# A change to a kernel

A Trainium2 kernel in raw Bass. Each change is traced through the code before it is run; then its result is given, and at the end why.

## The inputs

The reference program's inputs, by name, type and shape:

~~~text
L0_attn_x: float32 [8, 512, 128]
L0_attn_W_in: float32 [4, 128, 776]
L0_attn_conv_w: float32 [4, 512, 4]
L0_attn_conv_b: float32 [4, 512]
L0_attn_dt_bias: float32 [4, 8]
L0_attn_A_log: float32 [4, 8]
L0_attn_D: float32 [4, 8]
L0_attn_gate_norm_w: float32 [4, 256]
L0_attn_W_out: float32 [4, 256, 128]
L0_attn_block_norm_w: float32 [4, 128]
L0_attn_final_norm_w: float32 [128]
L0_ffn_norm_weight: float32 [128]
L0_ffn_router_w: float32 [8, 128]
L0_ffn_sw1: float32 [128, 512]
L0_ffn_sb1: float32 [512]
L0_ffn_sw2: float32 [512, 128]
L0_ffn_sb2: float32 [128]
L0_ffn_ew1: float32 [8, 128, 512]
L0_ffn_eb1: float32 [8, 512]
L0_ffn_ew2: float32 [8, 512, 128]
L0_ffn_eb2: float32 [8, 128]
L0_c: float32 [8, 128]
L0_wmod: float32 [128, 768]
~~~

## The kernel

This version passes the check below. Parts that the changes do not touch are left out, as marked.

~~~python
import concourse.bass as bass
from concourse import mybir
from contextlib import ExitStack
F32 = mybir.dt.float32
BF16 = mybir.dt.bfloat16
F32R = mybir.dt.float32r
ACT = mybir.ActivationFunctionType
ALU = mybir.AluOpType
AX = mybir.AxisListType
P = 128
NB, L, DM = 8, 512, 128
NL, DI, NH, HD, DS = 4, 256, 8, 32, 128
CH = 128
NC = L // CH
NE, HE = 8, 512
STEPS = NL * NB
EXPLN = "natural_log_exp_and_others"
C_WDT, C_BNW, C_CW, C_CB, C_DTB, C_NA, C_D, C_GW = 0, 32, 33, 49, 53, 54, 55, 57
NPAR = 60
NX = NE + 1
HT = HE // P
F_B1, F_B2, F_NW, F_FW, F_RW = 0, NX * HT, NX * HT + NX, NX * HT + NX + 1, NX * HT + NX + 2
NPAR2 = F_RW + NE
K_ID, K_MASK, K_SEL, K_SELX = 0, 128, 640, 1664
K_SELD, K_M1, K_M2, K_EPS5, K_EPS8, K_TRI = 1920, 1952, 1953, 1954, 1955, 1956
NCST = K_TRI + 64
W_COL = [DI, DI + P, 2 * DI, 2 * DI + DS, 0, P]
X0, X1, TB, TC = 0, 1, 2, 3
SILU_TURN = [3, 4, 0, 5]
TURN_BANK = [4, 6, 7, 4]
def wait(eng, sem, value):
    if isinstance(value, int) and value <= 0:
        return
    eng.wait_ge(sem, value)
def build(nc, x, w_in, w_out, par, cst, c_t, wmod, par2, w1, w2, out):
    ctx = ExitStack()
    with ctx:
        scope = [ctx]
        def sb(name, cols, dt=F32, parts=P):
            return scope[0].enter_context(nc.sbuf_tensor(name, [parts, cols], dt))
        def sem(name):
            return ctx.enter_context(nc.semaphore(name))
        bank = [ctx.enter_context(nc.psum_tensor(f"bank{i}", [P, 512], F32)) for i in range(8)]
        h = sb("h", NB * L)
        xT = sb("xT", NB * L)
        PAR = sb("PAR", NL * NPAR)
        CST = sb("CST", NCST)
        MOD = sb("MOD", 48)
        ident = CST[:, K_ID:K_ID + P]
        eps5, eps8 = CST[:, K_EPS5:K_EPS5 + 1], CST[:, K_EPS8:K_EPS8 + 1]
        mean128 = sb("mean128", P)
        mean256 = sb("mean256", P)
        idb, onesb = sb("idb", P, BF16), sb("onesb", P, BF16)
        maskb = sb("maskb", 512, BF16)
        selb = sb("selb", 1024, BF16)
        selxb = sb("selxb", 256, BF16)
        ones_row = sb("ones_row", P)
        PAR2 = sb("PAR2", NPAR2)
        RAW = [sb(f"RAW{w}", NX * HE) for w in range(2)]
        scope[0] = ExitStack()
        xin = sb("xin", NB * L)
        bst, mv, rstd, lnv = sb("bst", 32 * 6), sb("mv", 64), sb("rstd", 32), sb("lnv", 32)
        cT, cS, wm = sb("cT", NB), sb("cS", NB), sb("wm", 6 * DM)
        gsg = sb("gsg", 16)
        scope[0].close()
        scope[0] = ctx
        nH, nL = sb("nH", 2 * L, F32R), sb("nL", 2 * L, F32R)
        sqf, lnf, rf, nT = sb("sqf", L), sb("lnf", L), sb("rf", L), sb("nT", L)
        pr, prx, rnk, pm, cmb, cr = [sb(n, 32) for n in ("pr", "prx", "rnk", "pm", "cmb", "cr")]
        cgt, ceq = sb("cgt", 256), sb("ceq", 256)
        csum = sb("csum", 4)
        C3 = sb("C3", P, BF16)
        CT = sb("CT", L, BF16, parts=32)
        B2 = sb("B2", NX)
        nb1 = sb("nb1", NX)
        gaf = sb("gaf", NB)
        scope[0] = ExitStack()
        stmp = sb("stmp", DI)
        nselb = sb("nselb", 1024, BF16)
        WA = [sb(f"WA{t}", P) for t in range(6)]
        WDT = sb("WDT", 32)
        WO_raw = sb("WO_raw", 2 * DM)
        sqh, lnm, rB, hn = sb("sqh", L), sb("lnm", L), sb("rB", L), sb("hn", L)
        cv = [sb(f"cv{t}", L) for t in range(4)]
        xbc = [sb(f"xbc{t}", L) for t in range(4)]
        zraw = [sb(f"zraw{t}", L) for t in range(2)]
        u, ax, ex, ln1 = sb("u", P), sb("ax", P), sb("ex", P), sb("ln1", P)
        dt_, dA, cum, r1, r2 = sb("dt_", P), sb("dA", P), sb("cum", P), sb("r1", P), sb("r2", P)
        p0, p1, p2 = sb("p0", P, BF16), sb("p1", P, BF16), sb("p2", P, BF16)
        ecs, wdec, spend = sb("ecs", P), sb("wdec", P), sb("spend", 32, BF16)
        P4 = sb("P4", L, BF16, parts=32)
        DTW, dec = sb("DTW", 2 * P + 32), sb("dec", 32)
        xtok = [sb(f"xtok{c}", 384) for c in range(NC)]
        dtx = [sb(f"dtx{c}", DI) for c in range(NC)]
        xw = [sb(f"xw{c}", DI) for c in range(NC - 1)]
        E = [sb(f"E{g}", 512) for g in range(2)]
        M = [sb(f"M{i}", 512) for i in range(4)]
        S = [None] + [sb(f"S{c}", DI) for c in range(1, NC)]
        E2 = [sb(f"E2_{t}", 384) for t in range(2)]
        zs = sb("zs", 2 * 2 * L)
        yt = [sb(f"yt{t}", L) for t in range(2)]
        ti = [sb(f"ti{t}", 384) for t in range(2)]
        WO = sb("WO", 2 * DM)
        y2 = [sb(f"y2_{t}", L) for t in range(2)]
        sqy = [sb(f"sqy{t}", L) for t in range(2)]
        lnY, rY, o_sb = sb("lnY", L), sb("rY", L), sb("o_sb", L)
        xn = sqy
        scope[0].close()
        scope[0] = ctx
        WH = [sb(f"WH{w}", NX * HE, F32R) for w in range(2)]
        WL = [sb(f"WL{w}", NX * HE, F32R) for w in range(2)]
        hr = [RAW[0][:, t * L:(t + 1) * L] for t in range(HT - 1)]
        hH = [sb(f"hH{t}", L, F32R) for t in range(HT)]
        hL = [sb(f"hL{t}", L, F32R) for t in range(HT)]
        es, eb, ec, acc, fo, ob = [RAW[1][:, t * L:(t + 1) * L] for t in range(6)]
        def prep_bank(n):
            return bank[0 if isinstance(n, int) and n == 0 else 7]
        s_x = [sem(f"x{q}_in") for q in range(4)]
        s_cst, s_par, s_mod = sem("cst_in"), sem("par_in"), sem("mod_in")
        const_v, const_p = sem("const_v"), sem("const_p")
        bn_v, rstd_a, xn_v, xt_mm, xt_ev = sem("bn_v"), sem("rstd_a"), sem("xn_v"), sem("xt_mm"), sem("xt_ev")
        xr_mm = sem("xr_mm")
        cs_a, mod_mm, mod_v = sem("cs_a"), sem("mod_mm"), sem("mod_v")
        wa = [sem(f"wa{t}") for t in range(6)]
        zc_a, dec_a = sem("zc_a"), sem("dec_a")
        tap_v = [sem(f"tap{t}_v") for t in range(4)]
        s_wo, p4_in = sem("wo_in"), sem("p4_in")
        wdt_a, hup, sqh_a, ms_mm, rb_a, hn_v = sem("wdt_a"), sem("hup"), sem("sqh_a"), sem("ms_mm"), sem("rb_a"), sem("hn_v")
        dt_mm, pj_mm, silu_a, dtc_v, dta_a, tr_mm = sem("dt_mm"), sem("pj_mm"), sem("silu_a"), sem("dtc_v"), sem("dta_a"), sem("tr_mm")
        g_mm, t_mm, t_ev, d_mm, e_a, m_v, y_mm = sem("g_mm"), sem("t_mm"), sem("t_ev"), sem("d_mm"), sem("e_a"), sem("m_v"), sem("y_mm")
        px_p, st_mm, s_v, e2_mm, e2_a, yi_mm = sem("px_p"), sem("st_mm"), sem("s_v"), sem("e2_mm"), sem("e2_a"), sem("yi_mm")
        fin_v, fin_p, wos_a = sem("fin_v"), sem("fin_p"), sem("wos_a")
        sq_a, ss_mm, ry_a, out_mm, o_v = sem("sq_a"), sem("ss_mm"), sem("ry_a"), sem("out_mm"), sem("o_v")
        s_ffw, s_out = sem("ffw_in"), sem("out_done")
# ... lines 135 to 139 left out
        def steps(eng, body):
            body(0, A=True, B=False, C=False, N=True)
            body(1, A=True, B=True, C=False, N=True)
            body(2, A=True, B=True, C=True, N=True)
            with eng.Fori(3, STEPS - 1) as k:
                body(k, A=True, B=True, C=True, N=True)
            body(STEPS - 1, A=True, B=True, C=True, N=False)
            body(STEPS, A=False, B=True, C=True, N=False)
            body(STEPS + 1, A=False, B=False, C=True, N=False)
        def blocks(eng, body):
            body(0, prep=True)
            body(1, prep=True)
            with eng.Fori(2, NB - 1) as b:
                body(b, prep=True)
            body(NB - 1, prep=False)
        block = ctx.enter_context(nc.Block())
        @block.sync
        def _(sp):
            def rows(src, at, n):
                return src[bass.ds(at, P * n)].rearrange("(p n) -> p n", n=n)
            def load_input(q):
                sp.dma_start(xin[:, q * 1024:(q + 1) * 1024].rearrange("p (n d) -> p n d", d=DM),
                             x[q * 1024:(q + 1) * 1024, :].rearrange("(n p) d -> p n d", p=P)).then_inc(s_x[q], 16)
            load_input(0)
            sp.dma_start(CST[:, :], cst).then_inc(s_cst, 16)
            sp.dma_start(cT[:, :], c_t).then_inc(s_mod, 16)
            sp.dma_start(wm[:, :], wmod).then_inc(s_mod, 16)
            for q in range(1, 4):
                load_input(q)
            sp.dma_start(PAR[:, :], par).then_inc(s_par, 16)
            for t in range(6):
                sp.dma_start(WA[t][:, :], rows(w_in, t * P * P, P)).then_inc(wa[t], 16)
            sp.dma_start(PAR2[:, :], par2).then_inc(s_ffw, 16)
            for w, src in enumerate((w1, w2)):
                sp.dma_start(RAW[w][:, :], src).then_inc(s_ffw, 16)
            def body(k, A, B, C, N):
                if B:
                    j = k - 1
                    at_j = sp.snap(j // NB * (2 * DM * P))
                    wait(sp, wos_a, 2 * j)
                    sp.dma_start(WO_raw[:, :], rows(w_out, at_j, 2 * DM)).then_inc(s_wo, 16)
                if N:
                    at = [sp.snap((k + 1) // NB * (6 * P * P) + t * P * P) for t in range(6)]
                for t in range(6):
                    if N:
                        wait(sp, pj_mm, 6 * k + t + 1)
                        sp.dma_start(WA[t][:, :], rows(w_in, at[t], P)).then_inc(wa[t], 16)
                if A:
                    if B:
                        wait(sp, d_mm, 8 * k)
                    wait(sp, dtc_v, 11 * k + 9)
                    for c in range(NC):
                        sp.dma_start(P4[:, c * CH:(c + 1) * CH], p2[32 * c:32 * c + 32, :]).then_inc(p4_in, 16)
            steps(sp, body)
            sp.wait_ge(s_ffw, 48)
            def store(b):
                first_row = sp.snap(b * L)
                sp.wait_ge(ob_a, b + 1)
                sp.dma_start(out[bass.ds(first_row, L), :].rearrange("(s p) d -> p s d", p=P),
                             ob.rearrange("p (s d) -> p s d", s=4)).then_inc(s_out, 16)
            store(0)
            with sp.Fori(1, NB) as b:
                store(b)
            sp.wait_ge(s_out, 16 * NB)
        @block.tensor
        def _(pe):
            mm = nc.tensor.matmul
            pe.wait_ge(cs_a, 1)
            pe.wait_ge(s_mod, 32)
            for i in range(6):
                ins = mm(bank[4][:, 8 * i:8 * i + 8], wm[:, i * DM:(i + 1) * DM], cS[:, :], start=True, stop=True)
            ins.then_inc(mod_mm, 1)
            pe.wait_ge(s_cst, 16)
            for q in range(4):
                pe.wait_ge(s_x[q], 16)
                for odd in range(2):
                    wait(pe, xt_ev, 2 * q + odd - 1)
                    for n in range(4):
                        at = ((2 * q + odd) * 4 + n) * P
                        ins = nc.tensor.transpose(bank[2 * odd + 1][:, n * P:(n + 1) * P], xin[:, at:at + P], ident)
                    ins.then_inc(xr_mm, 1)
            def turn_input(b, odd):
                wait(pe, xn_v, b + 1)
                wait(pe, hup, b - 1)
                for n in range(4):
                    ins = nc.tensor.transpose(bank[2 + 4 * odd][:, n * P:(n + 1) * P], xn[odd][:, n * P:(n + 1) * P], ident)
                ins.then_inc(xt_mm, 1)
            for b in range(4):
                turn_input(b, b % 2)
            pe.wait_ge(const_v, 2)
            pe.wait_ge(sqh_a, 1)
            mm(bank[0][:, :], mean128[:, :], sqh[:, :], start=True, stop=True).then_inc(ms_mm, 1)
# ... lines 232 to 234 left out
            def square_mean(n):
                wait(pe, pa, 11 * n + 1)
                wait(pe, pv, 25 * n)
                mm(prep_bank(n)[:, :], mean128[:, :], sqf[:, :], start=True, stop=True).then_inc(pm_mm, 1)
            def mean(n):
                wait(pe, pv, 25 * n + 2)
                wait(pe, pa, 11 * n + 2)
                wait(pe, ob_a, n - 1)
                mm(prep_bank(n)[:, :], mean128[:, :], xT[:, bass.ds(n * L, L)], start=True, stop=True).then_inc(pm_mm, 1)
            def variance(n):
                wait(pe, pa, 11 * n + 4)
                mm(prep_bank(n)[:, :], mean128[:, :], sqf[:, :], start=True, stop=True).then_inc(pm_mm, 1)
            def square_mean_2(n):
                wait(pe, pa, 11 * n + 7)
                mm(prep_bank(n)[:, :], mean128[:, :], sqf[:, :], start=True, stop=True).then_inc(pm_mm, 1)
            def logits(n):
                wait(pe, pv, 25 * n + 6)
                for c in range(4):
                    ins = mm(prep_bank(n)[:, 8 * c:8 * c + 8], nT[:, c * P:(c + 1) * P], PAR2[:, F_RW:F_RW + NE],
                             start=True, stop=True)
                ins.then_inc(pm_mm, 1)
            NEXT = {9: square_mean, 15: mean, 19: variance, 25: square_mean_2, 31: logits}
            prepare = list(NEXT.values())
            def body(k, A, B, C, N):
                j, i2 = k - 1, k - 2
                if B and not A:
# ... lines 261 to 264 left out
                    for e in range(NX):
                        ins = mm(bank[1][:, e:e + 1], RAW[1][:, e * HE + (HT - 1) * P:(e + 1) * HE],
                                 PAR2[:, F_B1 + HT * e + HT - 1:F_B1 + HT * e + HT], start=True, stop=True)
                    ins.then_inc(bc_mm, 1)
                if A:
                    wait(pe, hn_v, k + 1)
                    wait(pe, wdt_a, k + 1)
                    wait(pe, s_v, 5 * j - 2)
                    for c in range(NC):
                        ins = mm(bank[4][32 * c:32 * c + 32, 0:CH], WDT[:, :], hn[:, c * CH:(c + 1) * CH],
                                 start=True, stop=True, tile_position=(0, 32 * c))
                    ins.then_inc(dt_mm, 1)
                def project(t):
                    wait(pe, wa[t], 16 * (k + 1))
                    wait(pe, tap_v[t - 2], 4 * (k + 1))
                    mm(bank[t % 2][:, :], WA[t][:, :], hn[:, :], start=True, stop=True).then_inc(pj_mm, 1)
                def square_mean():
                    wait(pe, sq_a, 2 * (i2 + 1))
                    if B:
                        wait(pe, t_ev, 4 * j + 2)
                    else:
                        wait(pe, fin_v, 4 * (i2 + 1))
                    mm(bank[6][:, :], mean256[:, :], sqy[0][:, :], start=True, stop=False)
                    mm(bank[6][:, :], mean256[:, :], sqy[1][:, :], start=False, stop=True).then_inc(ss_mm, 1)
                def project_out():
                    wait(pe, wos_a, 2 * (i2 + 1))
                    if B:
                        wait(pe, t_ev, 4 * j + 3)
                    mm(bank[7][:, :], WO[:, 0:DM], y2[0][:, :], start=True, stop=False)
                    mm(bank[7][:, :], WO[:, DM:2 * DM], y2[1][:, :], start=False, stop=True).then_inc(out_mm, 1)
                def turn(c):
                    if c == 0:
                        if A:
                            wait(pe, dtc_v, 11 * k + 1)
                        else:
                            wait(pe, s_v, 5 * j - 2)
                    elif c == 1:
                        wait(pe, fin_v, 4 * j - 3)
                    elif c == 2:
                        wait(pe, fin_v, 4 * j - 2)
                    else:
                        wait(pe, t_ev, 4 * j + 1)
                    for n, t in enumerate((X0, X1, TB)):
                        ins = nc.tensor.transpose(bank[TURN_BANK[c]][:, n * P:(n + 1) * P],
                                                  xbc[t][:, c * CH:(c + 1) * CH], ident)
                    ins.then_inc(t_mm, 1)
                def decays(c):
                    for g in range(2):
                        i = 2 * c + g
                        if i >= 2:
                            wait(pe, e_a, 8 * j + i - 1)
                        else:
                            if i == 0:
                                wait(pe, p4_in, 64 * (j + 1))
                            wait(pe, fin_v, 4 * j - 1 + g)
                        dst = bank[2 + g]
                        pc = P4[:, c * CH:(c + 1) * CH]
                        mm(dst[:, :], idb[:, :], maskb[:, :], start=True, stop=False)
                        mm(dst[:, :], pc, nselb[0:32, g * 512:(g + 1) * 512], start=False, stop=False)
                        for n in range(4):
                            hh = 4 * g + n
                            ins = mm(dst[:, n * P:(n + 1) * P], selb[0:32, hh * P:(hh + 1) * P], pc,
                                     start=False, stop=(n == 3))
                        ins.then_inc(d_mm, 1)
                def within(c):
                    wait(pe, m_v, 8 * j + 2 * c + 2)
                    wait(pe, px_p, 7 * j + 2 * c + 1)
                    if c == 0 and C:
                        wait(pe, ry_a, 2 * i2 + 1)
                        wait(pe, o_v, i2 + 1)
                    elif c == 0:
                        wait(pe, t_ev, 4 * j + 3)
                    for hh in range(NH):
                        q = 32 * (hh % 4)
                        ins = mm(bank[6 + hh // 4][q:q + 32, c * CH:(c + 1) * CH], dtx[c][:, hh * HD:(hh + 1) * HD],
                                 M[2 * (c % 2) + hh // 4][:, (hh % 4) * CH:(hh % 4 + 1) * CH], start=True, stop=True,
                                 tile_position=(0, q))
                    ins.then_inc(y_mm, 1)
                if B:
                    decays(0)
                    wait(pe, silu_a, 6 * j + 6)
                    wait(pe, s_v, 5 * j)
                    for c in range(NC):
                        cs = slice(c * CH, (c + 1) * CH)
                        ins = mm(bank[5][:, cs], xbc[TB][:, cs], xbc[TC][:, cs], start=True, stop=True)
                    ins.then_inc(g_mm, 1)
                    for c in range(3):
                        turn(c)
                if B:
                    decays(1)
                if A:
                    project(2)
                if B:
                    turn(3)
                def rows_of_heads(t):
                    if t == 0:
                        wait(pe, t_ev, 4 * j + 4)
                    else:
                        wait(pe, e2_a, 2 * j + 1)
                    mm(bank[4][:, 128:512], selxb[0:32, t * P:(t + 1) * P], P4[:, 128:512],
                       start=True, stop=True).then_inc(e2_mm, 1)
                if C and not B:
                    wait(pe, b2_v, 2)
                    wait(pe, pa, 11)
                    wait(pe, fin_v, 4 * STEPS)
                    network(0, 0, prep=True)
                if C:
                    square_mean()
# ... lines 373 to 378 left out
                if B:
                    decays(2)
                    rows_of_heads(0)
                    within(0)
                if A:
                    project(4)
                if B:
                    rows_of_heads(1)
                    decays(3)
                if B and not A:
                    prepare[3](0)
# ... lines 390 to 408 left out
                if B:
# ... lines 410 to 413 left out
                    mm(bank[4][:, DI:2 * DI], xtok[1][:, 256:384], xw[1][:, :], start=True, stop=True).then_inc(st_mm, 1)
                    wait(pe, m_v, 8 * j + 8)
                    wait(pe, px_p, 7 * j + 6)
                    mm(bank[5][:, 0:DI], xtok[2][:, 256:384], xw[2][:, :], start=True, stop=True).then_inc(st_mm, 1)
# ... lines 418 to 424 left out
                if B:
                    wait(pe, s_v, 5 * j + 5)
                    for t in range(2):
                        wait(pe, e_a, 8 * j + 7 + t)
                        for c in range(1, NC):
                            cs = slice(c * CH, (c + 1) * CH)
                            ins = mm(bank[2 + t][:, cs], S[c][:, t * P:(t + 1) * P], xbc[TC][:, cs], start=True, stop=True)
                        ins.then_inc(yi_mm, 1)
                if B and not A:
                    prepare[4](0)
            def project_early(n, t):
                wait(pe, wa[t], 16 * (n + 1))
                wait(pe, hn_v, n + 1)
                mm(bank[t][:, :], WA[t][:, :], hn[:, :], start=True, stop=True).then_inc(pj_mm, 1)
# ... lines 439 to 441 left out
            project_early(0, 1)
            pe.wait_ge(const_v, 9)
            pe.wait_ge(hup, NB)
            def turn_weights(n):
                wait(pe, pv, 25 * n + 24)
                for c in range(4):
                    ins = nc.tensor.transpose(bank[7][:, :].bitcast(BF16)[0:32, c * P:(c + 1) * P],
                                              C3[:, 32 * c:32 * c + 32], idb[:, :])
                ins.then_inc(pm_mm, 1)
            OWN = {5: turn_weights}
            def network(b, e, prep):
# ... lines 453 to 456 left out
                for t in range(HT):
# ... lines 458 to 468 left out
                    nl = nL[:, bass.ds((b % 2) * L, L)]
                    mm(bank[t][:, :], WH[0][:, w], nh, start=True, stop=False)
                    mm(bank[t][:, :], WL[0][:, w], nh, start=False, stop=False)
                    mm(bank[t][:, :], WH[0][:, w], nl, start=False, stop=True).then_inc(u_mm, 1)
                    if down:
                        down_product(q - 1, ep, t, first)
# ... lines 475 to 486 left out
                if down and ep > 0:
                    wait(pe, ec_v, b * NE - 1 if e == 0 else b * NE + ep - 1)
                    if ep == 1:
                        wait(pe, pv, 25 * b + 25)
                    mm(bank[6][:, :], selb[0:32, (ep - 1) * P:ep * P], CT[:, :],
                       start=True, stop=True).then_inc(cb_mm, 1)
            def body_ff(b, prep):
                for e in range(1 if isinstance(b, int) and b == 0 else 0, NX):
                    network(b, e, prep)
            def down_product(q, e, t, first):
# ... lines 497 to 504 left out
                w = slice(e * HE + t * P, e * HE + (t + 1) * P)
                dst = bank[4 + e % 2]
                mm(dst[:, :], WH[1][:, w], hH[t][:, :], start=(t == 0), stop=False)
                mm(dst[:, :], WL[1][:, w], hH[t][:, :], start=False, stop=False)
                wait(pe, lo_v, HT * q + t + 1)
                mm(dst[:, :], WH[1][:, w], hL[t][:, :], start=False, stop=(t == HT - 1)).then_inc(dn_mm, 1)
            def turn_out(b):
                wait(pe, fo_v, b + 1)
                for c in range(4):
                    ins = nc.tensor.transpose(bank[7][:, c * P:(c + 1) * P], fo[:, c * P:(c + 1) * P], ident)
                ins.then_inc(ft_mm, 1)
            steps(pe, body)
            blocks(pe, body_ff)
            for t in range(HT):
                down_product(NB * NX - 1, NX - 1, t, False)
            wait(pe, ec_v, NB * NE - 1)
            mm(bank[6][:, :], selb[0:32, (NE - 1) * P:NE * P], CT[:, :],
               start=True, stop=True).then_inc(cb_mm, 1)
            turn_out(NB - 1)
        @block.scalar
        def _(act):
# ... lines 526 to 533 left out
            def take_input(first, last):
                with act.Fori(first, last) as i:
                    for odd in range(2):
                        b = 2 * i + odd
                        act.wait_ge(xr_mm, b + 1)
                        f(xT[:, bass.ds(act.snap(b * L), L)], bank[2 * odd + 1][:, :], ACT.Copy).then_inc(xt_ev, 1)
# ... lines 540 to 545 left out
            def modulate_input(b, odd):
                act.wait_ge(xt_mm, b + 1)
                f(h[:, bass.ds(act.snap(b * L), L)], bank[2 + 4 * odd][:, :], ACT.Identity, scale=MOD[:, bass.ds(b + 8, 1)],
                  bias=MOD[:, bass.ds(b, 1)]).then_inc(hup, 1)
            def norm_square(n):
                wait(act, dt_mm, n)
                f(WDT[:, :], PAR[:, bass.ds(n // NB * NPAR + C_WDT, 32)], ACT.Copy).then_inc(wdt_a, 1)
                wait(act, hup, n + 1)
                wait(act, ms_mm, n)
                f(sqh[:, :], h[:, bass.ds(n % NB * L, L)], ACT.Square).then_inc(sqh_a, 1)
            def norm_log(n):
                wait(act, ms_mm, n + 1)
                f(lnm[:, :], bank[0][:, :], ACT.Ln, bias=eps5).then_inc(rb_a, 1)
            def norm_root(n):
                wait(act, rb_a, 2 * n + 1)
                wait(act, hn_v, n)
                f(rB[:, :], lnm[:, :], ACT.Exp, scale=-0.5).then_inc(rb_a, 1)
# ... lines 563 to 572 left out
            def split(e):
                for w in range(2):
                    cs = slice(e * HE, (e + 1) * HE)
                    f(WH[w][:, cs], RAW[w][:, cs], ACT.Copy).then_inc(wh_a, 1)
            def root(n, count, eps):
                f(lnf[:, :], prep_bank(n)[:, :], ACT.Ln, bias=eps).then_inc(pa, 1)
                wait(act, pa, 11 * n + count)
                f(rf[:, :], lnf[:, :], ACT.Exp, scale=-0.5).then_inc(pa, 1)
            def square_h(n):
                if isinstance(n, int) and n == 0:
                    wait(act, hup, NB + STEPS - NB + 1)
                f(sqf[:, :], h[:, bass.ds(n * L, L)], ACT.Square).then_inc(pa, 1)
            def root_h(n):
                wait(act, pm_mm, 6 * n + 1)
                root(n, 2, eps5)
            def square_x(n):
                wait(act, pv, 25 * n + 3)
                f(sqf[:, :], nT[:, :], ACT.Square).then_inc(pa, 1)
            def root_x(n):
                wait(act, pm_mm, 6 * n + 3)
                root(n, 5, eps5)
            def square_m(n):
                wait(act, pv, 25 * n + 5)
                f(sqf[:, :], nT[:, :], ACT.Square).then_inc(pa, 1)
            def root_m(n):
                wait(act, pm_mm, 6 * n + 4)
                root(n, 8, eps8)
            def halve(n):
                wait(act, pv, 25 * n + 6)
                f(nH[:, bass.ds((n % 2) * L, L)], nT[:, :], ACT.Copy).then_inc(pa, 1)
            def exp_logits(n):
                wait(act, pm_mm, 6 * n + 5)
                f(pr[:, :], prep_bank(n)[:, 0:32], ACT.Exp, scale=-1.0).then_inc(pa, 1)
            NEXT = {2: square_h, 9: root_h, 17: square_x, 20: root_x, 23: square_m, 26: root_m, 29: halve, 32: exp_logits}
            prepare = list(NEXT.values())
            def body(k, A, B, C, N):
                j, i2 = k - 1, k - 2
                def decay_exp(i):
                    wait(act, d_mm, 8 * j + i + 1)
                    wait(act, m_v, 8 * j + i - 1)
                    f(E[i % 2][:, :], bank[2 + i % 2][:, :], ACT.Exp).then_inc(e_a, 1)
                def row_exp(t):
                    wait(act, e2_mm, 2 * j + 1 + t)
                    if t == 0:
                        wait(act, fin_v, 4 * j)
                    f(E2[t][:, :], bank[4][:, 128:512], ACT.Exp).then_inc(e2_a, 1)
                def tap(t):
                    wait(act, pj_mm, 6 * k + t + 1)
                    wait(act, silu_a, 6 * (k - 1) + SILU_TURN[t] + 1)
                    f(cv[t][:, :], bank[t % 2][:, :], ACT.Identity, scale=PAR[:, bass.ds(pk + C_CW + 4 * t + 3, 1)],
                      bias=PAR[:, bass.ds(pk + C_CB + t, 1)]).then_inc(tap_v[t], 1)
                def turned(c):
                    wait(act, t_mm, 4 * j + c + 1)
                    if c == 0:
                        wait(act, px_p, 7 * j)
                        wait(act, st_mm, 2 * j)
                    f(xtok[c][:, :], bank[TURN_BANK[c]][:, 0:384], ACT.Copy).then_inc(t_ev, 1)
                nc.scalar.preload_act_table_set(EXPLN)
                if not B and C:
                    act.wait_ge(s_ffw, 48)
                    wait(act, fin_v, 4 * STEPS)
                    split(0)
                    split(1)
# ... lines 636 to 681 left out
                if A:
                    wait(act, dtc_v, 11 * k + 4)
                    f(ecs[:, :], cum[:, :], ACT.Exp, scale=-1.0, bias=cum[:, CH - 1:CH]).then_inc(dta_a, 1)
                if N:
                    norm_square(k + 1)
# ... lines 687 to 727 left out
                if A:
                    def silu(t):
                        wait(act, tap_v[t], 4 * (k + 1))
                        if t == TB:
                            wait(act, t_mm, 4 * k)
                        elif t == TC:
                            wait(act, yi_mm, 2 * k)
                        else:
                            wait(act, fin_v, 4 * (k - 1) + 1 + t)
                        f(xbc[t][:, :], cv[t][:, :], ACT.Silu).then_inc(silu_a, 1)
                    silu(TB)
# ... lines 739 to 746 left out
            def finish(q, e):
                wait(act, dn_mm, HT * (q + 1))
                f(es if e == 0 else eb, bank[4 + e % 2][:, :], ACT.Identity, bias=B2[:, e:e + 1]).then_inc(eo_a, 1)
# ... lines 750 to 775 left out
            def body_ff(b, prep):
                for e in range(1 if isinstance(b, int) and b == 0 else 0, NX):
                    network(b, e, prep)
            def copy_out(b):
                wait(act, ft_mm, b + 1)
                wait(act, s_out, 16 * b)
                f(ob, bank[7][:, :], ACT.Copy).then_inc(ob_a, 1)
# ... lines 783 to 791 left out
        def _(dve):
            tt, ts, stt = nc.vector.tensor_tensor, nc.vector.tensor_scalar, nc.vector.scalar_tensor_tensor
            cp = nc.vector.tensor_copy
            nc.vector.memset(mean128[:, :], 1.0 / DM).then_inc(const_v, 1)
            nc.vector.memset(mean256[:, :], 1.0 / DI).then_inc(const_v, 1)
            nc.vector.memset(ones_row[:, :], 1.0).then_inc(const_v, 1)
            nc.vector.memset(onesb[:, :], 1.0).then_inc(const_v, 1)
            for n in range(32):
                if n % 8 == 0:
# ... lines 801 to 806 left out
            dve.wait_ge(rstd_a, 1)
            cp(MOD[:, :], bank[4][:, 0:48]).then_inc(mod_v, 1)
            ts(PAR[:, :].rearrange("p (l n) -> p l n", n=NPAR)[:, :, C_NA],
               PAR[:, :].rearrange("p (l n) -> p l n", n=NPAR)[:, :, C_NA], -1.0, None, ALU.mult).then_inc(const_p, 1)
# ... lines 811 to 823 left out
            def normalise(b, odd):
                xb = xin[:, bass.ds(b * L, L)]
                wait(dve, xt_mm, b - 1)
                for n in range(4):
                    ins = ts(xn[odd][:, n * P:(n + 1) * P], xb[:, n * P:(n + 1) * P], mv[:, bass.ds(b * 8 + 2 * n, 1)],
                             rstd[:, bass.ds(b * 4 + n, 1)], ALU.subtract, ALU.mult)
                ins.then_inc(xn_v, 1)
            normalise(0, 0)
            normalise(1, 1)
            with dve.Fori(1, NB // 2) as i:
                normalise(2 * i, 0)
                normalise(2 * i + 1, 1)
            def v(ins, n=0, own=None):
                ins.then_inc(pv, 1)
                if own:
                    wait(dve, pv, 25 * n + own)
            def four(t):
                return t[:, :].rearrange("p (s e) -> p s e", s=4)
            def pairs(t):
                return t[:, :].rearrange("p (s e f) -> p s e f", s=4, e=NE)
            def add_mamba(n):
                xb = xT[:, bass.ds(n * L, L)]
                wait(dve, pa, 11 * n + 3)
                wait(dve, pv, 25 * n - 18)
                v(stt(out=nT[:, :], in0=h[:, bass.ds(n * L, L)], scalar=gaf[:, bass.ds(n, 1)], in1=rf[:, :],
                      op0=ALU.mult, op1=ALU.mult), n, 1)
                v(tt(xb, nT[:, :], xb, ALU.add), n, 2)
            def centre(n):
                wait(dve, pm_mm, 6 * n + 2)
                v(tt(nT[:, :], xT[:, bass.ds(n * L, L)], prep_bank(n)[:, :], ALU.subtract))
            def modulate(n):
                wait(dve, pa, 11 * n + 6)
                v(tt(nT[:, :], nT[:, :], rf[:, :], ALU.mult), n, 4)
                v(ts(nT[:, :], nT[:, :], MOD[:, bass.ds(n + 32, 1)], MOD[:, bass.ds(n + 24, 1)], ALU.mult, ALU.add))
            def scale(n):
                wait(dve, pa, 11 * n + 9)
                v(stt(out=nT[:, :], in0=nT[:, :], scalar=PAR2[:, F_NW:F_NW + 1], in1=rf[:, :], op0=ALU.mult, op1=ALU.mult))
            def halve(n):
                par = bass.ds((n % 2) * L, L)
                wait(dve, pa, 11 * n + 10)
                v(tt(nL[:, par], nT[:, :], nH[:, par].bitcast(F32), ALU.subtract))
            def sigmoid(n):
                wait(dve, pa, 11 * n + 11)
                v(ts(prx[:, :], pr[:, :], 1.0, None, ALU.add), n, 8)
                v(nc.vector.reciprocal(pm[:, :], prx[:, :]), n, 9)
            def rank(n):
                inner, outer = four(pm).unsqueeze(2).to_broadcast([P, 4, NE, NE]), four(pm).unsqueeze(3).to_broadcast([P, 4, NE, NE])
                tri = CST[:, K_TRI:K_TRI + 64].rearrange("p (e f) -> p e f", e=NE).unsqueeze(1).to_broadcast([P, 4, NE, NE])
                v(tt(pairs(cgt), inner, outer, ALU.is_gt))
                v(tt(pairs(ceq), inner, outer, ALU.is_equal), n, 11)
                v(tt(pairs(ceq), pairs(ceq), tri, ALU.mult), n, 12)
            def split(e):
                cs = slice(e * HE, (e + 1) * HE)
                wait(dve, wh_a, 2 * e + 1)
                tt(WL[0][:, cs], RAW[0][:, cs], WH[0][:, cs].bitcast(F32), ALU.subtract).then_inc(wl_v, 1)
            NEXT = {10: add_mamba, 16: centre, 21: modulate, 28: scale, 30: halve, 33: sigmoid, 34: rank}
            prepare = list(NEXT.values())
            def gate_and_bias():
                dve.wait_ge(s_ffw, 48)
                tt(gaf[:, :], MOD[:, 16:24], PAR2[:, F_FW:F_FW + 1].to_broadcast([P, NB]), ALU.mult).then_inc(c3_v, 1)
                nc.vector.memset(C3[:, :], 0.0).then_inc(c3_v, 1)
                b1_last = PAR2[:, F_B1:F_B1 + NX * HT].rearrange("p (e t) -> p e t", t=HT)[:, :, HT - 1]
                ts(nb1[:, :], b1_last, -1.0, None, ALU.mult).then_inc(b2_v, 1)
                dve.wait_ge(c3_v, 2)
            def second_bias():
                dve.wait_ge(bc_mm, 1)
                tt(B2[:, :], bank[1][:, 0:NX], PAR2[:, F_B2:F_B2 + NX], ALU.add).then_inc(b2_v, 1)
            def body(k, A, B, C, N):
                j, i2 = k - 1, k - 2
                if B and not A:
                    second_bias()
                if A:
                    pk = dve.snap(k // NB * NPAR)
                def step_size():
                    wait(dve, dt_mm, k + 1)
                    ts(u[:, :], bank[4][:, 0:CH], PAR[:, bass.ds(pk + C_DTB, 1)], None, ALU.add).then_inc(dtc_v, 1)
                def tap(t, s):
                    cw = pk + C_CW + 4 * t
                    src = bank[t % 2]
                    if s == 0:
                        wait(dve, pj_mm, 6 * k + t + 1)
                        wait(dve, silu_a, 6 * (k - 1) + SILU_TURN[t] + 1)
                        ts(cv[t][:, :], src[:, :], PAR[:, bass.ds(cw + 3, 1)], PAR[:, bass.ds(pk + C_CB + t, 1)],
                           ALU.mult, ALU.add).then_inc(tap_v[t], 1)
                    else:
                        wait(dve, tap_v[t], 4 * k + s)
                        stt(out=cv[t][:, s:L], in0=src[:, 0:L - s], scalar=PAR[:, bass.ds(cw + 3 - s, 1)],
                            in1=cv[t][:, s:L], op0=ALU.mult, op1=ALU.add).then_inc(tap_v[t], 1)
                def apply_decay(i):
                    c = i // 2
                    wait(dve, e_a, 8 * j + i + 1)
                    if i == 0:
                        wait(dve, g_mm, j + 1)
                    wait(dve, y_mm, 4 * j + c - 1)
                    tt(M[i % 4][:, :].rearrange("p (n t) -> p n t", n=4),
                       E[i % 2][:, :].rearrange("p (n t) -> p n t", n=4),
                       bank[5][:, c * CH:(c + 1) * CH].unsqueeze(1).to_broadcast([P, 4, CH]),
                       ALU.mult).then_inc(m_v, 1)
                def softplus():
                    wait(dve, dta_a, 5 * k + 3)
                    wait(dve, tr_mm, k)
                    stt(out=dt_[:, :], in0=u[:, :], scalar=0.0, in1=ln1[:, :], op0=ALU.max, op1=ALU.add).then_inc(dtc_v, 1)
                def step_decay():
                    wait(dve, dtc_v, 11 * k + 2)
                    ts(dA[:, :], dt_[:, :], PAR[:, bass.ds(pk + C_NA, 1)], None, ALU.mult).then_inc(dtc_v, 1)
                def running_sum():
                    wait(dve, dtc_v, 11 * k + 3)
                    nc.vector.tensor_tensor_scan(cum[:, :], ones_row[:, :], dA[:, :], 0.0, ALU.mult, ALU.add).then_inc(dtc_v, 1)
                def part_0():
                    wait(dve, dtc_v, 11 * k + 4)
                    cp(p0[:, :], cum[:, :]).then_inc(dtc_v, 1)
                def rest_1():
                    wait(dve, dtc_v, 11 * k + 5)
                    stt(out=r1[:, :], in0=p0[:, :], scalar=CST[:, K_M1:K_M1 + 1], in1=cum[:, :],
                        op0=ALU.mult, op1=ALU.add).then_inc(dtc_v, 1)
                def part_1():
                    wait(dve, dtc_v, 11 * k + 6)
                    cp(p1[:, :], r1[:, :]).then_inc(dtc_v, 1)
                def rest_2():
                    wait(dve, dtc_v, 11 * k + 7)
                    stt(out=r2[:, :], in0=p1[:, :], scalar=CST[:, K_M2:K_M2 + 1], in1=r1[:, :],
                        op0=ALU.mult, op1=ALU.add).then_inc(dtc_v, 1)
                def part_2():
                    wait(dve, dtc_v, 11 * k + 8)
                    wait(dve, p4_in, 64 * k)
                    cp(p2[:, :], r2[:, :]).then_inc(dtc_v, 1)
                def decay_to_end():
                    wait(dve, dta_a, 5 * k + 4)
                    tt(wdec[:, :], dt_[:, :], ecs[:, :], ALU.mult).then_inc(dtc_v, 1)
                def chunk_decay():
                    wait(dve, dtc_v, 11 * k + 9)
                    ts(spend[:, :], CST[:, K_SELD:K_SELD + 32], p2[:, CH - 1:CH], None, ALU.mult).then_inc(dtc_v, 1)
                def scale_out():
                    wait(dve, out_mm, i2 + 1)
                    wait(dve, ry_a, 2 * i2 + 2)
                    wait(dve, hup, NB + i2)
                    tt(o_sb[:, :], bank[7][:, :], rY[:, :], ALU.mult).then_inc(o_v, 1)
# ... lines 961 to 1024 left out
                if B:
                    wait(dve, st_mm, 2 * j + 1)
                    wait(dve, yi_mm, 2 * j)
                    cp(S[1][:, :], bank[4][:, 0:DI]).then_inc(s_v, 1)
                    wait(dve, dec_a, j + 1)
                    for c in range(2, NC):
                        wait(dve, s_v, 5 * j + 2 * c - 3)
                        tt(stmp[:, :].rearrange("p (h d) -> p h d", h=NH), S[c - 1][:, :].rearrange("p (h d) -> p h d", h=NH),
                           dec[:, (c - 1) * NH:c * NH].unsqueeze(2).to_broadcast([P, NH, HD]), ALU.mult).then_inc(s_v, 1)
                        wait(dve, s_v, 5 * j + 2 * c - 2)
                        if c == 3:
                            wait(dve, st_mm, 2 * j + 2)
                        new = bank[4][:, DI:2 * DI] if c == 2 else bank[5][:, 0:DI]
                        tt(S[c][:, :], stmp[:, :], new, ALU.add).then_inc(s_v, 1)
                    if not A:
                        prepare[3](0)
                        prepare[4](0)
                    for t in range(2):
                        if t == 0:
                            wait(dve, y_mm, 4 * j + 4)
                        wait(dve, fin_p, 4 * j - 2 + 2 * t)
                        stt(out=yt[t][:, :], in0=xbc[t][:, :], scalar=PAR[:, bass.ds(pj + C_D + t, 1)],
                            in1=bank[6 + t][:, :], op0=ALU.mult, op1=ALU.add).then_inc(fin_v, 1)
                    for t in range(2):
                        wait(dve, yi_mm, 2 * j + 1 + t)
                        wait(dve, e2_a, 2 * j + 1 + t)
                        tt(ti[t][:, :], bank[2 + t][:, 128:512], E2[t][:, :], ALU.mult).then_inc(fin_v, 1)
            def norm_apply(n):
                wait(dve, rb_a, 2 * n + 2)
                wait(dve, pj_mm, 6 * n)
                stt(out=hn[:, :], in0=h[:, bass.ds(n % NB * L, L)], scalar=PAR[:, bass.ds(n // NB * NPAR + C_BNW, 1)],
                    in1=rB[:, :], op0=ALU.mult, op1=ALU.mult).then_inc(hn_v, 1)
            norm_apply(0)
            dve.wait_ge(s_cst, 16)
            cp(idb[:, :], ident).then_inc(const_v, 1)
            cp(maskb[:, :], CST[:, K_MASK:K_MASK + 512]).then_inc(const_v, 1)
            cp(selb[:, :], CST[:, K_SEL:K_SEL + 1024]).then_inc(const_v, 1)
            ts(nselb[:, :], CST[:, K_SEL:K_SEL + 1024], -1.0, None, ALU.mult).then_inc(const_v, 1)
            cp(selxb[:, :], CST[:, K_SELX:K_SELX + 256]).then_inc(const_v, 1)
            def rank_2(n):
                v(tt(cgt[:, :], cgt[:, :], ceq[:, :], ALU.add), n, 13)
                v(nc.vector.tensor_reduce(rnk[:, :], cgt[:, :].rearrange("p (q f) -> p q f", f=NE), AX.X, ALU.add), n, 14)
            def routing(n):
                v(stt(out=pm[:, :], in0=rnk[:, :], scalar=1.5, in1=pm[:, :], op0=ALU.is_lt, op1=ALU.mult), n, 15)
                v(nc.vector.tensor_reduce(csum[:, :], four(pm), AX.X, ALU.add), n, 16)
                v(ts(csum[:, :], csum[:, :], 1e-6, None, ALU.add), n, 17)
                v(nc.vector.reciprocal(csum[:, :], csum[:, :]), n, 18)
                v(tt(four(cmb), four(pm), csum[:, :].unsqueeze(2).to_broadcast([P, 4, NE]), ALU.mult), n, 19)
            def parts(n):
                c3 = C3[:, :].rearrange("p (s q e) -> p s q e", s=4, q=4)
                wait(dve, pm_mm, 6 * n)
                v(cp(c3[:, :, 0, :], four(cmb)), n, 20)
                v(tt(four(cr), four(cmb), c3[:, :, 0, :], ALU.subtract), n, 21)
                v(cp(c3[:, :, 1, :], four(cr)), n, 22)
                v(tt(four(cr), four(cr), c3[:, :, 1, :], ALU.subtract), n, 23)
                v(cp(c3[:, :, 2, :], four(cr)))
            def weights_in(n):
                wait(dve, pm_mm, 6 * n + 6)
                wait(dve, cb_mm, NE * n)
                v(cp(CT[:, :], bank[7][:, :].bitcast(BF16)[0:32, 0:L]))
            OWN = {0: rank_2, 1: routing, 2: parts, 6: weights_in}
            def weigh(q, b, e):
                count = NE * b + e
                wait(dve, cb_mm, count)
                wait(dve, eo_a, q + 1)
                wait(dve, acc_p, count - 1)
                tt(ec, bank[6][:, :], eb, ALU.mult).then_inc(ec_v, 1)
            def finish(b):
                wait(dve, acc_p, NE * (b + 1))
                wait(dve, ft_mm, b)
                stt(out=fo, in0=acc, scalar=MOD[:, bass.ds(b + 40, 1)], in1=xT[:, bass.ds(b * L, L)],
                    op0=ALU.mult, op1=ALU.add).then_inc(fo_v, 1)
# ... lines 1097 to 1125 left out
            def body_ff(b, prep):
                for e in range(1 if isinstance(b, int) and b == 0 else 0, NX):
                    network(b, e, prep)
# ... lines 1129 to 1137 left out
        def _(pool):
            tt = nc.gpsimd.tensor_tensor
            def body(k, A, B, C, N):
                j, i2 = k - 1, k - 2
                if B:
                    wait(pool, dta_a, 5 * j + 5)
                    for c in range(NC):
                        xv = xtok[c][:, 0:DI].rearrange("p (h d) -> p h d", h=NH)
                        wait(pool, t_ev, 4 * j + c + 1)
                        wait(pool, y_mm, 4 * j - 3 + c)
                        tt(dtx[c][:, :].rearrange("p (h d) -> p h d", h=NH), xv,
                           DTW[:, 32 * c:32 * c + NH].unsqueeze(2).to_broadcast([P, NH, HD]), ALU.mult).then_inc(px_p, 1)
                        if c < NC - 1:
                            if c == 0:
                                wait(pool, st_mm, 2 * j)
                            tt(xw[c][:, :].rearrange("p (h d) -> p h d", h=NH), xv,
                               DTW[:, P + 32 * c:P + 32 * c + NH].unsqueeze(2).to_broadcast([P, NH, HD]),
                               ALU.mult).then_inc(px_p, 1)
                if not B and C:
# ... lines 1157 to 1165 left out
                if B:
                    for t in range(2):
                        wait(pool, fin_v, 4 * j + 3 + t)
                        tt(yt[t][:, 128:512], yt[t][:, 128:512], ti[t][:, :], ALU.add).then_inc(fin_p, 1)
                        wait(pool, fin_p, 4 * j + 1 + 2 * t)
# ... lines 1171 to 1175 left out
            def add_expert(e, b):
                wait(pool, ec_v, NE * b + e)
                if e == 1:
                    wait(pool, eo_a, NX * b + 1)
                    wait(pool, fo_v, b)
                    tt(acc, es, ec, ALU.add).then_inc(acc_p, 1)
                else:
                    wait(pool, acc_p, NE * b + e - 1)
                    tt(acc, acc, ec, ALU.add).then_inc(acc_p, 1)
# ... lines 1185 to 1189 left out
def constants():
# ... lines 1191 to 1194 left out
    c[:, K_MASK:K_MASK + 512] = np.tile(np.where(t >= p, 0.0, -1e30), (1, 4))
# ... lines 1196 to 1207 left out
def parameters(v):
# ... lines 1209 to 1211 left out
    for part in range(3):
        out[:, :, C_WDT + 8 * part:C_WDT + 8 * part + 8] = w_dt.transpose(1, 0, 2)
        for c in range(NC):
            q = 32 * c + 8 * part
            out[q:q + 8, :, C_DTB] = v["L0_attn_dt_bias"].T
# ... lines 1217 to 1237 left out
def projection(v):
    import numpy as np
    return np.stack([v["L0_attn_W_in"][:, :, c:c + P] for c in W_COL], axis=1).reshape(-1)
def kernel(**inputs):
# ... lines 1242 to 1258 left out
    arrays = {n: np.ascontiguousarray(a) for n, a in arrays.items()}
    nc = bacc.Bacc("TRN2", target_bir_lowering=False, num_devices=1)
    args = [nc.dram_tensor(n, a.shape, mybir.dt.from_np(a.dtype), kind="ExternalInput").ap() for n, a in arrays.items()]
    out = nc.dram_tensor("out", (NB * L, DM), F32, kind="ExternalOutput").ap()
# ... lines 1263 to 1266 left out
~~~

## The check

Each version is built for the chip and then run in the instruction-level simulator with its race detector on. The run must end, and the outputs must be finite and agree with the reference within bounds. A version can fail by a data race, a semaphore race, a deadlock, NaN or inf, wrong values, a read of memory that it has not written, or a refusal by the build. The simulator fills memory that was never written with NaN and refuses most reads of bytes that still belong to an earlier tile.

## Change 1, to the kernel above

~~~diff
--- before.py
+++ after.py
@@ -88,7 +88,7 @@
         dt_, dA, cum, r1, r2 = sb("dt_", P), sb("dA", P), sb("cum", P), sb("r1", P), sb("r2", P)
         p0, p1, p2 = sb("p0", P, BF16), sb("p1", P, BF16), sb("p2", P, BF16)
         ecs, wdec, spend = sb("ecs", P), sb("wdec", P), sb("spend", 32, BF16)
-        P4 = sb("P4", L, BF16, parts=32)
+        PC, P4 = sb("PC", P, BF16), sb("P4", L, BF16, parts=32)
         DTW, dec = sb("DTW", 2 * P + 32), sb("dec", 32)
         xtok = [sb(f"xtok{c}", 384) for c in range(NC)]
         dtx = [sb(f"dtx{c}", DI) for c in range(NC)]
@@ -188,7 +188,8 @@
                     if B:
                         wait(sp, d_mm, 8 * k)
                     wait(sp, dtc_v, 11 * k + 9)
-                    for c in range(NC):
+                    sp.dma_start(PC[:, :], p2[:, :]).then_inc(p4_in, 16)
+                    for c in range(1, NC):
                         sp.dma_start(P4[:, c * CH:(c + 1) * CH], p2[32 * c:32 * c + 32, :]).then_inc(p4_in, 16)
             steps(sp, body)
             sp.wait_ge(s_ffw, 48)
@@ -308,26 +309,30 @@
                         ins = nc.tensor.transpose(bank[TURN_BANK[c]][:, n * P:(n + 1) * P],
                                                   xbc[t][:, c * CH:(c + 1) * CH], ident)
                     ins.then_inc(t_mm, 1)
-                def decays(c):
-                    for g in range(2):
-                        i = 2 * c + g
-                        if i >= 2:
-                            wait(pe, e_a, 8 * j + i - 1)
+                def decays(n):
+                    pair, g = 2 * (n // 2), n % 2
+                    for b in range(2):
+                        if n:
+                            wait(pe, e_a, 8 * j + 2 * n + b - 1)
                         else:
-                            if i == 0:
+                            if b == 0:
                                 wait(pe, p4_in, 64 * (j + 1))
-                            wait(pe, fin_v, 4 * j - 1 + g)
-                        dst = bank[2 + g]
-                        pc = P4[:, c * CH:(c + 1) * CH]
-                        mm(dst[:, :], idb[:, :], maskb[:, :], start=True, stop=False)
-                        mm(dst[:, :], pc, nselb[0:32, g * 512:(g + 1) * 512], start=False, stop=False)
-                        for n in range(4):
-                            hh = 4 * g + n
-                            ins = mm(dst[:, n * P:(n + 1) * P], selb[0:32, hh * P:(hh + 1) * P], pc,
-                                     start=False, stop=(n == 3))
-                        ins.then_inc(d_mm, 1)
+                            wait(pe, fin_v, 4 * j - 1 + b)
+                        mm(bank[2 + b][:, :], idb[:, :], maskb[:, :], start=True, stop=False)
+                    for b in range(2):
+                        q = 32 * (pair + b)
+                        mm(bank[2 + b][:, :], PC[q:q + 32, :], nselb[q:q + 32, g * 512:(g + 1) * 512],
+                           start=False, stop=False, tile_position=(q, 0))
+                    for n4 in range(4):
+                        hh = 4 * g + n4
+                        for b in range(2):
+                            q = 32 * (pair + b)
+                            ins = mm(bank[2 + b][:, n4 * P:(n4 + 1) * P], selb[q:q + 32, hh * P:(hh + 1) * P],
+                                     PC[q:q + 32, :], start=False, stop=(n4 == 3), tile_position=(q, 0))
+                            if n4 == 3:
+                                ins.then_inc(d_mm, 1)
                 def within(c):
-                    wait(pe, m_v, 8 * j + 2 * c + 2)
+                    wait(pe, m_v, 8 * j + 4 * (c // 2) + 3 + c % 2)
                     wait(pe, px_p, 7 * j + 2 * c + 1)
                     if c == 0 and C:
                         wait(pe, ry_a, 2 * i2 + 1)
@@ -337,7 +342,7 @@
                     for hh in range(NH):
                         q = 32 * (hh % 4)
                         ins = mm(bank[6 + hh // 4][q:q + 32, c * CH:(c + 1) * CH], dtx[c][:, hh * HD:(hh + 1) * HD],
-                                 M[2 * (c % 2) + hh // 4][:, (hh % 4) * CH:(hh % 4 + 1) * CH], start=True, stop=True,
+                                 M[2 * (hh // 4) + c % 2][:, (hh % 4) * CH:(hh % 4 + 1) * CH], start=True, stop=True,
                                  tile_position=(0, q))
                     ins.then_inc(y_mm, 1)
                 if B:
@@ -910,7 +915,7 @@
                         stt(out=cv[t][:, s:L], in0=src[:, 0:L - s], scalar=PAR[:, bass.ds(cw + 3 - s, 1)],
                             in1=cv[t][:, s:L], op0=ALU.mult, op1=ALU.add).then_inc(tap_v[t], 1)
                 def apply_decay(i):
-                    c = i // 2
+                    c = 2 * (i // 4) + i % 2
                     wait(dve, e_a, 8 * j + i + 1)
                     if i == 0:
                         wait(dve, g_mm, j + 1)
~~~

### Trace

1. Hunks in diff order.
 - `PC, P4 = sb("PC", P, BF16), ...` adds an SBUF tile of 128 partitions by 256 bytes in the Mamba scope.
 - The sync hunk replaces the copy of chunk 0 into `P4` by a copy of the whole `p2` into `PC`; `P4` keeps chunks 1 to 3; `p4_in`.
 - `decays(n)` now covers two chunks and one head group: banks 2 and 3, `PC`, `nselb`, `selb`, row tiles 0/32/64/96, waits on `e_a`, `p4_in`, `fin_v`, increments of `d_mm`.
 - `within` changes its `m_v` wait and its `M` index.
 - `apply_decay` changes `c`, which feeds its `y_mm` wait and its slice of bank 5.

2. Space, in bytes per partition, because the scope is large.
 - Base: h and xT 32768, PAR 960, CST 8080, MOD 192, means 1024, idb/onesb 512, maskb 1024, selb 2048, selxb 512, ones_row 512, PAR2 220, RAW 36864, giving 84716.
 - From nH/nL to gaf: 8192 + 8192 + 768 + 2048 + 16 + 256 + 1024 + 36 + 36 + 32 = 20600, giving 105316.
 - Mamba scope up to zraw: 35968. From u to p2: 5376. PC: 256. ecs, wdec, spend, P4, DTW, dec: 3392. xtok to S: 28672. E2 to ti: 18432. WO, y2, sqy, lnY, rY, o_sb: 15360. Together 107456.
 - The total is 212772. The Trainium skill gives about 208 KiB usable, which is 212992. Some 220 bytes remain. Rounding each tile to 32 bytes adds 92 and still fits. The allocator's padding is not printed, so a thin risk stays, but the sum itself fits.

3. Does the 256-byte shift move a live tile under a feed-forward tile? Those tiles end at 105316 + 73728 + 16384 = 195428. `WO` now starts at 197412 and stood at 197156 before; `y2`, `sqy`, `rY` lie higher. `xin` and its companions end at 105580, far below `PC`. E2, zs, yt and ti overlap `hH`/`hL` in almost the same places as before. The late work's tiles only move farther away.

4. Who writes the bytes of `PC`, and does anything still read `P4[:, 0:128]`? `p2` is written on all 128 partitions by `cp(p2[:, :], r2[:, :])`, and the DMA waits for `dtc_v` 11k+9, the increment of that copy. The printed readers of `P4` are `P4[:, 128:512]` in `rows_of_heads`. All are written.

5. DMA counts: `PC` plus chunks 1, 2, 3 is four DMAs, so 64 per step. `wait(pe, p4_in, 64 * (j + 1))` waits for the full total of all DMAs issued so far, so no partial completion can satisfy it. `part_2` at step k waits for 64k before overwriting `p2`. The next step's DMAs wait for `d_mm` 8k. These counts close exactly.

6. Is `d_mm` still 8 per step, and does 8k cover all readers? Each `decays(n)` increments once for b=0 and once for b=1 at `n4 == 3`, and n runs 0 to 3. The final increment in `decays(3)` follows both `rows_of_heads` on TensorE, whose matmuls complete in program order. Neither `PC` nor `P4` is overwritten early.

7. Index mapping, i = 2n + b. Chunk is 2*(n//2)+b and group n%2.
 - n=0: i=0 is chunk 0 group 0, i=1 is chunk 1 group 0. n=1: i=2, 3 are chunks 0, 1 group 1. n=2: i=4, 5 are chunks 2, 3 group 0. n=3: i=6, 7 are chunks 2, 3 group 1.
 - `c = 2 * (i // 4) + i % 2` gives 0,1,0,1,2,3,2,3, which matches. ScalarE still takes `bank[2 + i % 2]`, and i%2 = b.
 - `M[i % 4]` is 2*group + c%2, the index `within` now reads.
 - `within` waits for `m_v` 8j+3, 4, 7, 8 for c = 0..3: the counts after i = 2, 3, 6, 7. Correct.

8. Can `apply_decay` overwrite `M` too soon? i=4 and 6 reuse M[0] and M[2] of chunk 0 and wait for `y_mm` 4j+1. i=5 and 7 reuse chunk 1's tiles and wait for 4j+2. i=0 and 2 wait for 4j-1, the previous step's chunk 2; i=1 and 3 for 4j, its chunk 3. Each equals the last reader's count.

9. PSUM reuse: for n=1, b=0 waits for `e_a` 8j+1 (bank 2 read by exp 0) and b=1 for 8j+2. For n=3 the values are 8j+5 and 8j+6. For n=0 the `fin_v` waits are 4j-1 and 4j, so both `ti` reads of the previous step are over. Bank 5 is later overwritten only after `m_v` 8j+8 in the printed line.

10. Row tiles: the Trainium skill says different row tiles may not access one bank at once. Here b=0 uses rows q with bank 2 and b=1 rows q+32 with bank 3, so one bank gets one small row tile within a group. The mask matmul takes all 128 rows, so each small tile shares rows with it and follows in order. `start=True` on the mask clears that bank only, and each bank holds one group. Rows 0, 32, 64 and 96 are legal starts, and both operands start at q, matching `tile_position=(q, 0)`. The next user, `rows_of_heads`, writes bank 4.

11. Does the new wait order close a cycle? `decays(3)` needs exp 5, which needs `m_v` 8j+4, from apply 3, which needs only the previous step. Apply 5 now needs `within(1)`, formerly `within(0)`; exp 7 needs apply 5 through `m_v` 8j+6. `within(1)` needs `m_v` 8j+4 and `px_p` 7j+3. No printed wait leads back. The exact place of `within(1)` among the projections and of apply 5 among the taps lies in lines 390 to 408 and 961 to 1024, which are left out. A projection placed ahead of `within(1)` that waits for a tap queued behind apply 5 would hang, but nothing printed shows one.

12. Values: do `selb[q:q+32]` and `nselb[q:q+32]` for q = 32, 64, 96 repeat rows 0 to 31? Both tiles are written on all 128 partitions by copies of `CST[:, K_SEL:K_SEL + 1024]`, so they are not unwritten. The contents are set in `constants`, whose K_SEL lines are left out. `parameters` repeats its head rows at `q = 32 * c + 8 * part`, a layout that fits a repeated selector but does not prove one. If those rows were zero, the decays of chunks 1 to 3 would vanish and the values would be wrong.

13. Weighing: no certain fault appears. Counts, indices, PSUM and tile reuse close on printed lines. What remains is the unseen selector rows, the unseen queue positions around apply 5, and 220 bytes of space. The riskiest new access is `PC[q:q + 32, :]` against `selb[q:q + 32, ...]`; its ordering is closed by `wait(pe, p4_in, 64 * (j + 1))`. The forecast is a pass, with wrong values the likeliest alternative.

Verdict before the run: it passes the check (chance of passing: 68 in 100).

### Result

The version was refused by the build.

~~~text
AssertionError: ran out of SBUF while allocating tensor o_sb (dt.float32[128, 512]); need 2048B, have 2016B (base=227328, top=229344)
  line 1268, in kernel: build(nc, *args, out)
  line 106, in build: lnY, rY, o_sb = sb("lnY", L), sb("rY", L), sb("o_sb", L)
  line 40, in sb: return scope[0].enter_context(nc.sbuf_tensor(name, [parts, cols], dt))
~~~

## Trying a fix

The allocation of `o_sb`, a `[128, 512]` float32 tile, needs 2048 bytes per partition and finds 2016, from base 227328 to top 229344: 32 bytes short. The change adds `PC`, 128 BF16 columns or 256 bytes, yet leaves `P4` at `L` columns, 1024 bytes. Without `PC` the base would be 227072, and `o_sb` would end at 229120, 224 bytes below the top. Step 2 judged that the sum fits; the message overrules it. A repair must free at least 32 bytes. `P4` is the place: chunk 0 now goes only to `PC`, and the remaining copies and the printed reader use columns 128 to 511. Cutting the dead 128 columns frees exactly 256 bytes, provided that the copies and the reader shift down by one chunk.

~~~diff
--- before.py
+++ after.py
@@ -89,5 +89,5 @@
         p0, p1, p2 = sb("p0", P, BF16), sb("p1", P, BF16), sb("p2", P, BF16)
         ecs, wdec, spend = sb("ecs", P), sb("wdec", P), sb("spend", 32, BF16)
-        PC, P4 = sb("PC", P, BF16), sb("P4", L, BF16, parts=32)
+        PC, P4 = sb("PC", P, BF16), sb("P4", L - CH, BF16, parts=32)
         DTW, dec = sb("DTW", 2 * P + 32), sb("dec", 32)
         xtok = [sb(f"xtok{c}", 384) for c in range(NC)]
@@ -191,5 +191,5 @@
                     sp.dma_start(PC[:, :], p2[:, :]).then_inc(p4_in, 16)
                     for c in range(1, NC):
-                        sp.dma_start(P4[:, c * CH:(c + 1) * CH], p2[32 * c:32 * c + 32, :]).then_inc(p4_in, 16)
+                        sp.dma_start(P4[:, (c - 1) * CH:c * CH], p2[32 * c:32 * c + 32, :]).then_inc(p4_in, 16)
             steps(sp, body)
             sp.wait_ge(s_ffw, 48)
@@ -367,5 +367,5 @@
                     else:
                         wait(pe, e2_a, 2 * j + 1)
-                    mm(bank[4][:, 128:512], selxb[0:32, t * P:(t + 1) * P], P4[:, 128:512],
+                    mm(bank[4][:, 128:512], selxb[0:32, t * P:(t + 1) * P], P4[:, :],
                        start=True, stop=True).then_inc(e2_mm, 1)
                 if C and not B:
~~~

`PC` and `P4` together take 256 + 768 = 1024 bytes, what `P4` alone took before the change, so `o_sb` ends at 229120 and every later tile regains its old place. The four DMAs and the 64 per step stay. The matmul still reads 384 columns, chunks 1 to 3 in order. Risks that the build error hid are the selector rows 32 to 127 and the unseen place of `within(1)` against the taps behind apply 5; a pass remains likelier. Chance of passing: 72 in 100.

The patched version passed the check.

The patch cures the fault: the build now places every tile, and the run ended with right values in the simulator, though not on a chip. It gives up no part of the change and no overlap, and adds no wait. The right values also bear out that no left-out line needed the dropped columns of `P4`. The three edits were only run together, so none is proven alone.

## Why change 1 failed

The deciding rule is that all tiles allocated at the same time, those of the open scope and those outside it, must fit under the allocator's own top. That exact limit comes from the message; the Trainium skill gives only an approximate usable size. Before the change, nothing but spare room at the end of the Mamba scope protected the allocation of `o_sb`; no line reserves or checks that room.

On a chip. The build refuses this version, so no program exists and nothing reaches a chip.

The trace in hindsight. Step 2 went wrong. Its sum of 212772 and its 92 bytes of rounding both recount correctly, but it then held that "Some 220 bytes remain" and that rounding "still fits". That took "about 208 KiB usable" as exactly 212992. With rounding only 128 bytes remained, and the message's base and top imply 160 more in use or held back: 128 below the base that no printed size explains, and 32 at the top.

Those 160 bytes show only in the message, yet a margin of 128 bytes against an approximate limit could not support "the sum itself fits". Steps 1 and 4 held what was needed to see the waste: the change stops writing `P4[:, 0:128]`, and no printed line reads it, but its 256 bytes stayed allocated beside `PC`.

Step 13 repeats the 220 bytes, forgets the rounding, and takes wrong values as the likeliest alternative; space should have come first. Step 11 says that apply 3 "needs only the previous step"; that holds for its `y_mm` wait alone, since it also waits for `e_a` 8j+4, which comes from this step's exp 3. That slip does not bear on the refusal. The doubts of steps 11 and 12 about queue positions and selector rows did not come true: the patched version keeps that code, and its run ended with right values.

To carry over. When a change adds an SBUF tile to a nearly full kernel, round every tile up as the allocator does and treat a remainder of a hundred or so bytes under the skill's approximate 208 KiB as no proof of a fit, since the builder may hold back some bytes itself. Then look for columns that the change leaves unused, and shrink their tile with it.
